# A change to a kernel

A Trainium2 kernel in raw Bass. Each change is traced through the code before it is run; then its result is given, and at the end why.

## The inputs

From the reference program:

~~~python
kernel_name = 'mk_adaln_d2_jaxref_r8_e86b7f'
~~~

The reference program's inputs, by name, type and shape:

~~~text
L0_attn_x: float32 [8, 1024, 128]
L0_attn_Wq: float32 [512, 128]
L0_attn_Wk: float32 [512, 128]
L0_attn_Wv: float32 [1024, 128]
L0_ffn_w_q: float32 [128, 2048]
L0_ffn_bn_gamma: float32 [2048]
L0_ffn_bn_beta: float32 [2048]
L0_ffn_keys: float32 [8, 32, 2, 128]
L0_ffn_down_embed: float32 [1024, 128]
L0_ffn_up_embed: float32 [1024, 128]
L0_c: float32 [8, 128]
L0_wmod: float32 [128, 768]
L1_attn_W_qkva: float32 [384, 128]
L1_attn_gamma: float32 [128]
L1_ffn_W_r: float32 [128, 128]
L1_ffn_W_k: float32 [128, 128]
L1_ffn_W_v: float32 [128, 128]
L1_ffn_mu_r: float32 [128]
L1_ffn_mu_k: float32 [128]
L1_c: float32 [8, 128]
L1_wmod: float32 [128, 768]
~~~

## The kernel

This version passes the check below. Parts that the changes do not touch are left out, as marked.

~~~python
from contextlib import ExitStack
import concourse.bass as bass
from concourse import mybir
P = 128
B, N, D = 8, 1024, 128
TB = N // P
TT = B * TB
# ... lines 8 to 14 stand in the diff
ACT = mybir.ActivationFunctionType
AX = mybir.AxisListType
F32 = mybir.dt.float32
F32R = mybir.dt.float32r
F16 = mybir.dt.float16
U16 = mybir.dt.uint16
U32 = mybir.dt.uint32
def spread(ap, axis, count):
    ap = ap.unsqueeze(axis)
    shape = list(ap.shape)
    shape[axis] = count
    return ap.broadcast_to(shape)
class Chain:
    def __init__(self, eng, sem, base):
        self.eng, self.sem, self.base, self.n = eng, sem, base, 0
# ... lines 30 to 33 left out
def build_modulation(nc, tag, cT, wmod, small_ident, mod, last_gate, ones, banks):
    with ExitStack() as ctx:
        c_sb = ctx.enter_context(nc.sbuf_tensor(f"c_sb{tag}", [P, B], F32))
        w_sb = ctx.enter_context(nc.sbuf_tensor(f"wmod_sb{tag}", [P, 6 * D], F32))
        e_sb = ctx.enter_context(nc.sbuf_tensor(f"e_sb{tag}", [P, 3, B], F32))
# ... lines 39 to 52 left out
        def part(k):
            return slice(k * 384, (k + 1) * 384)
# ... lines 55 to 60 left out
        def _(act):
            act.wait_ge(loaded, 48)
            nc.scalar.activation(e_sb[:, 0, :], c_sb[:], ACT.Exp, scale=-1.0).then_inc(exp_done, 1)
            for b in range(B):
                act.wait_ge(bank_full, 2 * b + 1)
                nc.scalar.activation(mod[:, 0:3, b, :], banks[b % 2][:, 0:384].rearrange("p (j d) -> p j d", j=3), ACT.Copy).then_inc(low_read, 1)
        @block.tensor
        def _(pe):
            pe.wait_ge(loaded, 48)
            pe.wait_ge(silu_ready, 1)
            for k in range(2):
                mm = nc.tensor.matmul(banks[0][0:B, k * 512:k * 512 + 384], e_sb[:, 1, :], w_sb[:, part(k)], start=True, stop=True)
            mm.then_inc(rows_full, 1)
# ... lines 74 to 81 left out
        def _(dve):
# ... lines 83 to 86 left out
            link(nc.vector.tensor_scalar(e_sb[:, 1, :], e_sb[:, 0, :], 1.0, None, ALU.add))
            link(nc.vector.reciprocal(e_sb[:, 2, :], e_sb[:, 1, :]))
            nc.vector.tensor_tensor(e_sb[:, 1, :], e_sb[:, 2, :], c_sb[:], ALU.mult).then_inc(silu_ready, 1)
            link(nc.vector.tensor_copy(pick[:], spread(id_sb[:], 2, P)))
            dve.wait_ge(rows_full, 1)
            link(nc.vector.tensor_copy(rows[:].rearrange("b (k j) -> b k j", k=2), banks[0][0:B, :].rearrange("b (k j) -> b k j", k=2)[:, :, 0:384]))
            for j in (1, 4):
                chunk = rows[:, j * D:(j + 1) * D]
                link(nc.vector.tensor_scalar(chunk, chunk, 1.0, None, ALU.add))
            for j in (2, 5):
                g = rows[:, j * D:(j + 1) * D]
                link(nc.vector.tensor_scalar(tmp[:, 0], g, 0.0, 2.0, ALU.is_ge, ALU.mult))
                link(nc.vector.scalar_tensor_tensor(tmp[:, 1], g, -1.0, g, ALU.mult, ALU.max))
                link(nc.vector.tensor_scalar(tmp[:, 1], tmp[:, 1], 0.25, None, ALU.max))
                gate_made = nc.vector.scalar_tensor_tensor(g, tmp[:, 0], -1.0, tmp[:, 1], ALU.add, ALU.mult)
# ... lines 102 to 104 left out
            for b in range(B):
                dve.wait_ge(bank_full, 2 * b + 2)
                chunks = banks[b % 2][:, 512:512 + 384].rearrange("p (j d) -> p j d", j=3)
                nc.vector.tensor_copy(mod[:, 3:5, b, :], chunks[:, 0:2]).then_inc(high_read, 1)
                nc.vector.tensor_copy(last_gate[:, b, :], chunks[:, 2]).then_inc(high_read, 1)
def build_attention(nc, x_dram, w_qk, wv, xt, mod, ident, ident_dram, half_neg, bank2, ring, obank, x_scratch):
    with ExitStack() as ctx:
        def sb(name, shape, dt=F32):
            return ctx.enter_context(nc.sbuf_tensor(name, shape, dt))
        def sem(name):
            return ctx.enter_context(nc.semaphore(name))
        w_qk_sb = sb("w_qk_sb", [P, H, 2 * R])
        wv_sb = sb("wv_sb", [P, H, D])
        h_tok = sb("h_tok", [P, TB, D])
        hT = sb("hT", [P, N])
        centred = sb("centred", [P, TB, D])
        stats = sb("stats", [P, 4, TB])
        q_hh = [sb(f"q_hh{i}", [P, N], F32R) for i in range(2)]
# ... lines 123 to 129 stand in the diff
        recip = sb("recip", [P, TB])
        acc = sb("acc", [P, TB, D])
        probs = sb("probs", [P, 2, TB, HALF])
        st = [bank2[i // 2][:, (i % 2) * HALF:(i % 2 + 1) * HALF] for i in range(4)]
        first_x_loaded = sem("first_x_loaded")
        x_loaded = sem("x_loaded")
        w_loaded = sem("w_loaded")
        var_ready = sem("var_ready")
        rstd_ready = sem("rstd_ready")
        h_ready = sem("h_ready")
        hT_ready = sem("hT_ready")
        ring_full = [sem(f"ring_full{r}") for r in range(2)]
# ... lines 142 to 179 stand in the diff
        def located(b, kind, ahead, *rest):
            b1 = b if isinstance(b, int) else 1
            return place[(kind, (b1 + ahead if kind == "t" else b1 * H + ahead), *rest)]
        def shift(b, value, per):
            return value if isinstance(b, int) else (b - 1) * per + value
        def bank_of(at):
            return at % 2
        def filled(b, at):
            return shift(b, at // 2 + 1, per_batch // 2)
        def released(b, at):
            kind, n = uses[at][0], uses[at][1]
            if kind == "t":
# ... lines 192 to 199 stand in the diff
        def batches(eng, body):
            body(0, True, False)
            with eng.Fori(1, B - 1) as b:
# ... lines 203 to 211 stand in the diff
            sp.dma_start(xt[:, 0:TB, :], x_dram[:, 0:TB, :]).then_inc(first_x_loaded, 16)
            sp.dma_start(w_qk_sb[:], w_qk).then_inc(w_loaded, 16)
            sp.dma_start(ident[:], ident_dram).then_inc(w_loaded, 16)
            sp.dma_start(wv_sb[:], wv).then_inc(w_loaded, 16)
            for b in range(1, B):
                sp.dma_start(xt[:, b * TB:(b + 1) * TB, :], x_dram[:, b * TB:(b + 1) * TB, :]).then_inc(x_loaded, 16)
            with sp.Fori(0, B) as b:
                sp.wait_ge(x_ready, b + 1)
                sp.dma_start(x_scratch[:, bass.ds(b * TB, TB), :], xt[:, bass.ds(b * TB, TB), :]).then_inc(x_stored, 16)
        @block.gpsimd
        def _(pool):
# ... lines 223 to 228 stand in the diff
            def second_k(g, h):
                pool.wait_ge(hi_ready, 6 * g + 6)
                if not (isinstance(g, int) and g < 2):
                    pool.wait_ge(st_full[3], 4 * (g - 1))
                nc.gpsimd.sem_inc(turns, 1)
                nc.gpsimd.tensor_copy(k_h1[h % 2][0:R, :], k_hl[h % 2][0:R, :].bitcast(F32)).then_inc(k2_ready, 1)
            def body(b, first, last):
                for h in range(H):
                    g = b * H + h
# ... lines 238 to 249 stand in the diff
        def _(act):
            def wait_full(b, at):
                act.wait_ge(ring_full[bank_of(at)], filled(b, at))
            def turned_h(b, ahead):
                for k in range(2):
                    at = located(b, "t", ahead, k)
                    wait_full(b, at)
                    nc.scalar.activation(hT[:, k * HALF:(k + 1) * HALF], ring[bank_of(at)][:], ACT.Copy).then_inc(hT_ready, 1)
            def q_and_k(b, h):
                s = h % 2
                if not (isinstance(b, int) and b * H + h < 2):
                    act.wait_ge(st_full[3], 4 * (b * H + h - 1))
                for k in range(2):
                    cols = slice(k * HALF, (k + 1) * HALF)
                    at = located(b, "p", h, k)
                    wait_full(b, at)
                    bank = ring[bank_of(at)]
# ... lines 267 to 280 stand in the diff
                    wait_full(b, at)
# ... lines 282 to 289 stand in the diff
                for h in range(H):
# ... lines 291 to 322 stand in the diff
                    link(nc.vector.tensor_reduce(mean, src, AX.X, ALU.add))
                    link(nc.vector.tensor_scalar(mean, mean, 1.0 / D, None, ALU.mult))
                elif n == 1:
                    link(nc.vector.tensor_tensor(centred[:], src, spread(mean, 2, D), ALU.subtract))
                elif n == 2:
                    link(nc.vector.tensor_tensor(h_tok[:], centred[:], centred[:], ALU.mult))
                elif n == 3:
                    link(nc.vector.tensor_reduce(total, h_tok[:], AX.X, ALU.add))
                elif n == 4:
# ... lines 332 to 350 stand in the diff
                s, g = h % 2, b * H + h
                if not (isinstance(b, int) and g < 2):
                    dve.wait_ge(st_full[3], 4 * (g - 1))
                for k in range(2):
                    cols = slice(k * HALF, (k + 1) * HALF)
                    bank = ring[bank_of(located(b, "p", h, k))]
                    dve.wait_ge(hi_ready, 6 * g + 3 * k + 3)
                    nc.vector.tensor_tensor(q_lm[s][0:R, cols], bank[0:R, :], q_hh[s][0:R, cols].bitcast(F32), ALU.subtract).then_inc(lo_ready, 1)
                    nc.vector.tensor_tensor(k_hl[s][R:P, cols], bank[R:P, :], k_hl[s][0:R, cols].bitcast(F32), ALU.subtract).then_inc(lo_ready, 1)
            def row_maxima(b, h, i):
                if i == 0 and not (isinstance(b, int) and b * H + h == 0):
                    dve.wait_ge(max_ready, b * H + h)
                for k in range(2):
                    at = located(b, "a", h, i, k)
                    wait_full(b, at)
                    nc.vector.tensor_reduce(maxes[:, i, k:k + 1], ring[bank_of(at)][:], AX.X, ALU.max).then_inc(rows_maxed, 1)
            def whole_max(b, h):
                g = b * H + h
                dve.wait_ge(rows_maxed, (g + 1) * 2 * TB + 1)
# ... lines 370 to 389 stand in the diff
            def body(b, first, last, base):
                link = Chain(dve, steps, base)
                for h in range(H):
                    more = not (last and h == H - 1)
                    for s in range(2 * TB):
                        if 3 <= s <= 10 and more:
# ... lines 396 to 404 stand in the diff
                            if h == 1:
                                second_norm(link, s - 11, b - 1, None)
                            elif s >= 13:
                                second_norm(link, s - 8, b - 1, 2 * b + 1)
                        if s >= 11 and h in (3, 4) and not last:
                            if h == 3:
                                first_norm(link, s - 11, b + 1, None)
                            elif s >= 13:
                                first_norm(link, s - 8, b + 1, 2 * b + 2)
                    if not (last and h >= H - 2):
# ... lines 415 to 422 stand in the diff
            q_and_k(0, 0)
            for i in range(TB):
                row_maxima(0, 0, i)
            whole_max(0, 0)
            q_and_k(0, 1)
            done = link.n
            dve.wait_ge(x_loaded, 16 * (B - 1))
            done += body(0, True, False, done)
            with dve.Fori(1, B - 1) as b:
                n = body(b, False, False, done + (b - 1) * STEPS_LOOP)
                assert n == STEPS_LOOP, n
# ... lines 434 to 442 stand in the diff
        @block.tensor
        def _(pe):
            pe.wait_ge(w_loaded, 48)
            pe.wait_ge(consts, 5)
            def take(b, at):
                if at >= 2:
                    sem_, count = released(b, at - 2)
                    pe.wait_ge(sem_, count + 1)
                return ring[bank_of(at)]
            def give(at, instruction):
                instruction.then_inc(ring_full[bank_of(at)], 1)
            def turn_h(b, ahead):
                pe.wait_ge(h_ready, b + ahead + 1)
                for k in range(2):
                    at = located(b, "t", ahead, k)
                    bank = take(b, at)
                    for i in range(4):
                        mm = nc.tensor.transpose(bank[:, i * P:(i + 1) * P], h_tok[:, 4 * k + i, :], ident[:])
                    give(at, mm)
            def q_and_k(b, h, batch):
                pe.wait_ge(hT_ready, 2 * batch + 3)
                for k in range(2):
# ... lines 465 to 478 stand in the diff
                    pe.wait_ge(lo_ready, (b * H + h) * 4 + 5)
                for k in range(2):
                    at = located(b, "a", h, i, k)
                    bank = take(b, at)
                    give(at, nc.tensor.matmul(bank[:], q_hh[s][:, i * P:(i + 1) * P], k_hl[s][:, k * HALF:(k + 1) * HALF], start=True, stop=True))
            def turn_max(b, h):
                pe.wait_ge(max_ready, b * H + h + 1)
                for k in range(2):
                    at = located(b, "r", h, k)
                    bank = take(b, at)
                    for i in range(4):
                        mm = nc.tensor.matmul(bank[0:1, i * P:(i + 1) * P], row_max[:, 4 * k + i:4 * k + i + 1], ident_r[:], start=True, stop=True)
                    give(at, mm)
            def scores(b, h, s):
                g, w, half, i = b * H + h, h % 2, s // TB, s % TB
                if s == 0:
                    pe.wait_ge(neg_ready, 2 * g + 3)
                    pe.wait_ge(k2_ready, g + 1)
                if not (isinstance(g, int) and g == 0 and s < 4):
                    pe.wait_ge(st_free[s % 4], 4 * g + s // 4 + 1)
# ... lines 499 to 517 stand in the diff
                    for s in range(2 * TB):
# ... lines 519 to 547 stand in the diff
    with ExitStack() as ctx:
        def sb(name, shape, dt=F32):
            return ctx.enter_context(nc.sbuf_tensor(name, shape, dt))
        def sem(name):
            return ctx.enter_context(nc.semaphore(name))
        wq_sb = sb("pk_wq", [P, G, P])
# ... lines 554 to 582 left out
        def _(sp):
            for dst, src in ((wq_sb, "w_q"), (wqT, "w_qT"), (keysT, "keysT"), (gamma, "bn_gamma"), (beta, "bn_beta")):
                sp.dma_start(dst[:], a[src]).then_inc(loaded, 16)
            for dst, src in expert_loads:
                sp.dma_start(dst[:], a[src]).then_inc(experts_loaded, 16)
            sp.wait_ge(experts_loaded, 64)
        @block.scalar
        def _(act):
            act.wait_ge(experts_loaded, 64)
            nc.scalar.activation(low_iota[:], count[:], ACT.Copy).then_inc(consts_made, 1)
            nc.scalar.activation(high_iota[:], spread(count[:, 0:8], 2, 2), ACT.Copy).then_inc(consts_made, 1)
            nc.scalar.activation(slot_iota[:], spread(count[:, 0:SLOTS], 2, P), ACT.Copy).then_inc(consts_made, 1)
            nc.scalar.activation(mask_w[:], half_mask[:], ACT.Copy, scale=W_SCALE).then_inc(consts_made, 1)
# ... lines 596 to 600 left out
        def _(dve):
            link = Chain(dve, steps, 0)
            nc.vector.tensor_reduce(tile_sum[:], hc[:].rearrange("p t d -> p d t"), AX.X, ALU.add).then_inc(tile_sum_ready, 1)
            dve.wait_ge(sum_done, 1)
            nc.vector.tensor_scalar(mean_b[:], banks[0][:, 0:D], 1.0 / ntok, None, ALU.mult).then_inc(mean_ready, 1)
            dve.wait_ge(mean_ready, 1)
            for b in range(B):
                tiles = slice(b * TB, (b + 1) * TB)
                nc.vector.tensor_tensor(hc[:, tiles, :], hc[:, tiles, :], spread(mean_b[:], 1, TB), ALU.subtract).then_inc(hc_ready, 1)
            dve.wait_ge(sum_done, 2)
            link(nc.vector.tensor_scalar(mean_col[:], banks[1][:, 0:1], 1.0 / ntok, None, ALU.mult))
# ... lines 612 to 614 left out
            nc.vector.tensor_scalar(cov[:], banks[0][:, 0:D], 1.0 / ntok, None, ALU.mult).then_inc(cov_ready, 1)
            for k in range(4):
                groups = slice(4 * k, 4 * k + 4)
                dve.wait_ge(wc_full, k + 1)
                nc.vector.tensor_tensor(prod[:], banks[2 + k % 2][:].rearrange("p (g d) -> p g d", g=4), wqT[:, groups, :], ALU.mult).then_inc(wc_read, 1)
                dve.wait_ge(wc_read, k + 1)
                link(nc.vector.tensor_reduce(var[:, 0, groups], prod[:], AX.X, ALU.add))
            nc.vector.tensor_scalar(var[:, 1, :], var[:, 0, :], BN_EPS, None, ALU.add).then_inc(var_ready, 1)
            dve.wait_ge(rstd_ready, 1)
            link(nc.vector.tensor_tensor(var[:, 3, :], var[:, 2, :], gamma[:], ALU.mult))
            nc.vector.tensor_tensor(keys_s[:], keysT[:], spread(var[:, 3, :], 2, NK), ALU.mult).then_inc(keys_ready, 1)
# ... lines 626 to 629 left out
        def _(pe):
# ... lines 631 to 634 left out
            for g in range(G):
                mm = nc.tensor.matmul(wide[0:1, 512 + g * NK:512 + (g + 1) * NK], beta[:, g:g + 1], keysT[:, g, :], start=True, stop=True)
            mm.then_inc(bias_done, 1)
            pe.wait_ge(mean_ready, 1)
            for t in range(TT):
                if t % TB == 0:
                    pe.wait_ge(hc_ready, t // TB + 1)
                mm = nc.tensor.matmul(banks[0][:, 0:D], hc[:, t, :], hc[:, t, :], start=(t == 0), stop=(t == TT - 1))
            mm.then_inc(gram_done, 1)
            pe.wait_ge(cov_ready, 1)
            for k in range(4):
                if k >= 2:
                    pe.wait_ge(wc_read, k - 1)
                for g in range(4):
                    mm = nc.tensor.matmul(banks[2 + k % 2][:, g * D:(g + 1) * D], wq_sb[:, 4 * k + g, :], cov[:], start=True, stop=True)
                mm.then_inc(wc_full, 1)
            pe.wait_ge(keys_ready, 1)
            for g in range(G):
                mm = nc.tensor.matmul(wide[:, g * NK:(g + 1) * NK], wqT[:, g, :], keys_s[:, g, :], start=True, stop=True)
            mm.then_inc(tables_done, 1)
# ... lines 655 to 658 left out
def build_experts(nc, x2, x_scratch, hc, ident, ones, banks, wide, w_eff, sim_bias, mean_col, low_iota, high_iota, slot_iota, mask_w, downT, up):
    with ExitStack() as ctx:
        def sb(name, shape, dt=F32):
            return ctx.enter_context(nc.sbuf_tensor(name, shape, dt))
        def sem(name):
            return ctx.enter_context(nc.semaphore(name))
        low_hot = sb("low_hot", [P, P, P], F16)
        hcT = sb("hcT", [P, 2 * P])
        hT = sb("pk_hT", [P, 2 * P])
# ... lines 668 to 688 left out
        turns = sem("ex_turns")
# ... lines 690 to 692 left out
        hT_ready = sem("ex_hT")
# ... lines 694 to 719 left out
        def _(act):
            def front(u):
                act.wait_ge(turned_h, u + 1)
                nc.scalar.activation(hcT[:], h_bank[:, 0:2 * P], ACT.Copy).then_inc(hT_ready, 1)
                nc.scalar.activation(hT[:], h_bank[:, 0:2 * P], ACT.Identity, bias=mean_col[:]).then_inc(hT_ready, 1)
                for q in range(2):
                    act.wait_ge(sims_full, 2 * u + q + 1)
                    nc.scalar.activation(sims[:, q].rearrange("p s h k -> p (s h k)"), sim_bank[q][:], ACT.Copy).then_inc(sims_read, 1)
            def exponentials(u):
# ... lines 729 to 731 left out
                nc.scalar.activation(to_turn[:, 0:2, :], chosen_u[:, 1:3, :], ACT.Copy).then_inc(cast_done, 1)
            def turned_ids(u):
                act.wait_ge(turned, u + 1)
                nc.scalar.activation(ids[:], spread(turn_bank[:, 0:256].rearrange("p (s t) -> p s t", s=2), 3, 2), ACT.Copy).then_inc(ids_ready, 1)
                for q in range(2):
                    nc.scalar.activation(parts[:, 0, :, q], turn_bank[:, 256:384], ACT.Copy, scale=mask_w[:, q:q + 1]).then_inc(coarse_ready, 1)
# ... lines 738 to 742 left out
            def back(u):
                act.wait_ge(out_full, u + 1)
                nc.scalar.activation(hc[:, bass.ds(2 * u, 2), :], turn_bank[:, 0:256].rearrange("p (q d) -> p q d", q=2), ACT.Copy, scale=1.0 / W_SCALE).then_inc(out_read, 1)
            nc.scalar.sem_inc(out_read, 1)
# ... lines 747 to 763 left out
        def _(dve):
            x_top, y_top = top[:, 0], top[:, 1]
            x_id, y_id = (top_i[:, s].rearrange("p g k -> p k g") for s in range(2))
            def front(u, base):
# ... lines 768 to 770 left out
                for q in range(2):
                    for s in range(2):
                        for h in range(H):
                            last = nc.vector.max(top[:, s, q * H + h, :], sims[:, q, s, h, :])
# ... lines 775 to 792 left out
                for g in range(2 * H):
                    last = nc.vector.max_index(best_i[:, :, g], best[:, g, :], cand[:, g, :])
# ... lines 795 to 815 left out
            def one_hots(u, base):
# ... lines 817 to 828 left out
                for part in range(2):
                    last = nc.vector.tensor_tensor(value_hot[:, :, part, :].rearrange("p t (e q) -> p t e q", q=2), high_hot[:],
# ... lines 831 to 852 left out
        def _(pe):
            def front(u):
                for q in range(2):
                    src = hc[:, 2 * u + q, :] if isinstance(u, int) else hc_stage[:, q, :]
                    mm = nc.tensor.transpose(h_bank[:, q * P:(q + 1) * P], src, ident[:])
# ... lines 858 to 864 left out
            def activations(u):
                pe.wait_ge(hT_ready, 2 * u + 2)
                for k in range(2):
                    for e in range(4):
                        col = (4 * k + e) * P
                        mm = nc.tensor.matmul(wide[k][:, e * 2 * P:(e + 1) * 2 * P], downT[:, col:col + P], hT[:], start=True, stop=True)
                    mm.then_inc(g_full, 1)
            def turn(u):
# ... lines 873 to 876 left out
                for s in range(3):
                    mm = nc.tensor.transpose(turn_bank[:, s * P:(s + 1) * P], to_turn[:, s, :], ident[:])
                mm.then_inc(turned, 1)
            def expert_weights(u):
                pe.wait_ge(hots_ready, 2 * u + 2)
                pe.wait_ge(g_ready, 2 * u + 2)
                for t in range(P):
                    col = 512 * (t // 32 % 2) + 16 * (t % 32)
                    for part in range(2):
                        mm = nc.tensor.matmul(wide[t // 64][:, col:col + 16], low_hot[:, t, :], value_hot[:, t, part, :],
# ... lines 887 to 889 left out
            def combine(u):
# ... lines 891 to 896 left out
                for q in range(2):
                    for e in range(8):
                        mm = nc.tensor.matmul(turn_bank[:, q * D:(q + 1) * D], z[:, e, q, :], up[:, e, :], start=(e == 0), stop=(e == 7))
# ... lines 900 to 925 left out
def build_second_layer(nc, a, xt, hc, gate0, mod, gate1, ident, half_neg, ring, obank, wide, out):
    with ExitStack() as ctx:
        def sb(name, shape, dt=F32):
            return ctx.enter_context(nc.sbuf_tensor(name, shape, dt))
        def sem(name):
            return ctx.enter_context(nc.semaphore(name))
        w_qkva = sb("w_qkva", [P, 3 * D])
        w_rkv = sb("w_rkv", [P, 3, D])
        cols = sb("cols", [P, 4])
# ... lines 935 to 937 left out
        centred = {r: sb(f"l1_centred_{r}", [P, TB, D]) for r in ("scan", "mix")}
        h_tok = {r: sb(f"l1_h_{r}", [P, TB, D]) for r in ("scan", "mix")}
# ... lines 940 to 951 left out
        consts = sem("l1_consts")
# ... lines 953 to 987 left out
        def half(k):
# ... lines 989 to 999 left out
        def _(pool):
# ... lines 1001 to 1006 left out
            def rstd(which, n):
# ... lines 1008 to 1063 left out
        def _(dve):
            def tiles_of(t, b):
                return t[:, bass.ds(b * TB, TB), :]
            def row(m, b):
                return spread(m[:, bass.ds(b, 1), :].rearrange("p o d -> p (o d)"), 1, TB)
            def centre(link, which, b):
                c, st, src = centred[which], stats[which], tiles_of(xt, b)
# ... lines 1071 to 1165 left out
        def _(pe):
            def turn(bank, src, tiles):
                for i, t in enumerate(tiles):
                    mm = nc.tensor.transpose(bank[:, i * P:(i + 1) * P], src(t), ident[:])
# ... lines 1170 to 1235 left out
def build(nc, args, out):
    with ExitStack() as ctx:
        def sb(name, shape, dt=F32):
            return ctx.enter_context(nc.sbuf_tensor(name, shape, dt))
        bank2 = [ctx.enter_context(nc.psum_tensor(f"bank2_{i}", [P, N], F32)) for i in range(2)]
        ring = [ctx.enter_context(nc.psum_tensor(f"ring{i}", [P, 512], F32)) for i in range(2)]
        obank = [ctx.enter_context(nc.psum_tensor(f"obank{i}", [P, 512], F32)) for i in range(2)]
        xt = sb("xt", [P, TT, D])
        gate0 = sb("gate0", [P, B, D])
        ident = sb("ident_sb", [P, P])
# ... lines 1246 to 1251 left out
        with nc.sbuf_tensor("mod0", [P, 5, B, D], F32) as mod:
# ... lines 1253 to 1256 left out
        with ExitStack() as experts:
            def ex(name, shape, dt=F32):
                return experts.enter_context(nc.sbuf_tensor(name, shape, dt))
# ... lines 1260 to 1269 left out
        mod = sb("mod1", [P, 5, B, D])
# ... lines 1271 to 1311 left out
~~~

## The check

Each version is built for the chip and then run in the instruction-level simulator with its race detector on. The run must end, and the outputs must be finite and agree with the reference within bounds. A version can fail by a data race, a semaphore race, a deadlock, NaN or inf, wrong values, a read of memory that it has not written, or a refusal by the build. The simulator fills memory that was never written with NaN and refuses most reads of bytes that still belong to an earlier tile. The race detector takes semaphore waits and drains, with what follows from them, as order. Queue order serves between TensorE's matmuls and transposes, except in the row-tile case below; on another engine it does not order a compute instruction's write after an earlier compute instruction's read, whatever the distance. It also counts as data races, when nothing orders them, two engines on one PSUM bank and 32-partition quadrant, reads included; two matmuls from different row tiles of one tiling mode into one bank and quadrant; and two Pool instructions in which different Q7 cores both read or both write the same 16 partitions, the cores being counted from each operand's start partition. A wait on an engine's compute instruction covers its earlier compute instructions. Most reads of SBUF or PSUM bytes last written under another tensor's name are refused, padding included.

## Change 1, to the kernel above

~~~diff
--- before.py
+++ after.py
@@ -8,7 +8,9 @@
 H, R = 8, 64
 G = 16
 NK, TOPK = 32, 8
-STEPS_LOOP = 79
+STEPS_LOOP = 47
+LAG = 3
+OUT_1, OUT_0 = (5, 6), (13, 14)
 LN_EPS, BN_EPS, NORM_EPS = 1e-5, 1e-5, 1e-12
 HALF = N // 2
 ALU = mybir.AluOpType
@@ -123,7 +125,13 @@
         q_lm = [sb(f"q_lm{i}", [R + 1, N], F32R) for i in range(2)]
         k_hl = [sb(f"k_hl{i}", [P, N], F32R) for i in range(2)]
         k_h1 = [sb(f"k_h1{i}", [R + 1, N], F32R) for i in range(2)]
-        v_one = [sb(f"v_one{i}", [P, TB, D + 1]) for i in range(2)]
+        turns_m = sb("turns_m", [P, B, P])
+        turn_now = sb("turn_now", [P, P])
+        shift_col = sb("shift_col", [P, 2, B])
+        x1_next = sb("x1_next", [P, TB, D])
+        x1 = sb("x1", [P, TB, D])
+        w_out = [sb(f"w_out{i}", [P, D + 1]) for i in range(2)]
+        sums = [sb(f"sums{i}", [P, HALF]) for i in range(2)]
         maxes = sb("maxes", [P, TB, 2])
         row_max = sb("row_max", [P, TB], F32R)
         ident_r = sb("ident_r", [P, P], F32R)
@@ -142,38 +150,53 @@
         hi_ready = sem("hi_ready")
         lo_ready = sem("lo_ready")
         k2_ready = sem("k2_ready")
-        v_ready = sem("v_ready")
+        w_ready = sem("w_ready")
+        turns_made = sem("turns_made")
+        turn_ready = sem("turn_ready")
+        x1_made = sem("x1_made")
+        x1_ready = sem("x1_ready")
+        product_done = sem("product_done")
+        sum_read = sem("sum_read")
         rows_maxed = sem("rows_maxed")
         max_ready = sem("max_ready")
         neg_ready = sem("neg_ready")
         st_full = [sem(f"st_full{r}") for r in range(4)]
         st_free = [sem(f"st_free{r}") for r in range(4)]
-        o_full = [sem(f"o_full{r}") for r in range(2)]
-        o_read = [sem(f"o_read{r}") for r in range(2)]
+        o_read = sem("o_read")
         x_ready = sem("x_ready")
         x_stored = sem("x_stored")
         h2_ready = sem("h2_ready")
         consts = sem("attn_consts")
         steps = sem("attn_steps")
         turns = sem("turns")
-        primed = [hT_ready, lo_ready, v_ready, rows_maxed, neg_ready, *st_free, *o_read]
+        primed = [hT_ready, lo_ready, w_ready, rows_maxed, neg_ready, *st_free, o_read]
         def iteration_uses(b, h):
             g, last = b * H + h, b == B - 1
+            more = not (last and h == H - 1)
             found = []
-            if not (last and h == H - 1):
-                found += [("a", g + 1, i, k) for i in range(TB) for k in range(2)]
-                found += [(kind, g + 1, k) for kind in "vr" for k in range(2)]
-            if h == H - 2 and not last:
-                found += [("t", b + 1, k) for k in range(2)]
+            for s in range(2 * TB):
+                if 3 <= s <= 10 and more:
+                    found += [("a", g + 1, s - 3, k) for k in range(2)]
+                if s in OUT_1 and g > 0:
+                    found += [("o", g - 1, 2 + OUT_1.index(s))]
+                if s == 11 and more:
+                    found += [("w", g + 1)]
+                if s == 12 and more:
+                    found += [("r", g + 1, k) for k in range(2)]
+                if s == 13 and h == H - 2 and not last:
+                    found += [("t", b + 1, k) for k in range(2)]
+                if s in OUT_0:
+                    found += [("o", g, OUT_0.index(s))]
             if not (last and h >= H - 2):
                 found += [("p", g + 2, k) for k in range(2)]
             return found
         uses = [("t", 0, 0), ("t", 0, 1), ("p", 0, 0), ("p", 0, 1)]
         uses += [("a", 0, i, k) for i in range(TB) for k in range(2)]
-        uses += [("v", 0, 0), ("v", 0, 1), ("r", 0, 0), ("r", 0, 1), ("p", 1, 0), ("p", 1, 1)]
+        uses += [("w", 0), ("r", 0, 0), ("r", 0, 1), ("p", 1, 0), ("p", 1, 1)]
         for b_ in range(B):
             for h_ in range(H):
                 uses += iteration_uses(b_, h_)
+        uses += [("o", B * H - 1, 2), ("o", B * H - 1, 3)]
         place = {key: n for n, key in enumerate(uses)}
         per_batch = place[("r", 3 * H, 0)] - place[("r", 2 * H, 0)]
         assert per_batch % 2 == 0
@@ -192,8 +215,10 @@
                 return hT_ready, shift(b, 2 * n + uses[at][2] + 1, 2)
             if kind == "p":
                 return lo_ready, shift(b, 4 * n + 2 * uses[at][2] + 2, 4 * H)
-            if kind == "v":
-                return v_ready, shift(b, 2 * n + uses[at][2] + 1, 2 * H)
+            if kind == "w":
+                return w_ready, shift(b, n + 1, H)
+            if kind == "o":
+                return o_read, shift(b, 8 * n + 2 * uses[at][2] + 2, 8 * H)
             if kind == "a":
                 return rows_maxed, shift(b, 2 * TB * n + 2 * uses[at][2] + uses[at][3] + 1, 2 * TB * H)
             return neg_ready, shift(b, 2 * n + uses[at][2] + 1, 2 * H)
@@ -203,9 +228,7 @@
                 body(b, False, False)
             body(B - 1, False, True)
         def product_at(s):
-            if s >= 10:
-                return 0, 0, s - 10
-            return (1, 1, s - 2) if s >= 2 else (1, 0, s + 6)
+            return (1, s + 2 * TB - LAG) if s < LAG else (0, s - LAG)
         block = ctx.enter_context(nc.Block())
         @block.sync
         def _(sp):
@@ -223,6 +246,12 @@
             for s in primed:
                 nc.gpsimd.sem_inc(s, 1)
             pool.wait_ge(consts, 5)
+            def turn_of(b):
+                nc.gpsimd.sem_inc(turns, 1)
+                nc.gpsimd.tensor_copy(turn_now[:], turns_m[:, bass.ds(b, 1), :].rearrange("p o d -> p (o d)")).then_inc(turn_ready, 1)
+            def keys_of(i):
+                nc.gpsimd.sem_inc(turns, 1)
+                nc.gpsimd.tensor_copy(x1[:, i, :], x1_next[:, i, :]).then_inc(x1_ready, 1)
             def rstd(n):
                 pool.wait_ge(var_ready, n)
                 nc.gpsimd.tensor_tensor(stats[:, 3, :], stats[:, 2, :], half_neg[:, 0:TB], ALU.pow).then_inc(rstd_ready, 1)
@@ -238,12 +267,27 @@
                     for s in range(2 * TB):
                         if s == 4 and not (last and h == H - 1):
                             second_k(g + 1, h + 1)
+                        if s == 5 and h == H - 1 and not last:
+                            pool.wait_ge(ring_full[bank_of(located(b, "w", h))], filled(b, located(b, "w", h)))
+                            turn_of(b + 1)
+                        behind, at = product_at(s)
+                        if at >= TB and ((h == H - 1 and not behind and not last) or (h == 0 and behind and not first)):
+                            now = b if behind else b + 1
+                            if at == TB:
+                                pool.wait_ge(x1_made, now + 1)
+                            pool.wait_ge(product_done, (now * H - 1) * 2 * TB + at + 1)
+                            keys_of(at - TB)
                         if not first and h == 2 and s == 1:
                             rstd(2 * b + 1)
                         if not last and h == 4 and s == 1:
                             rstd(2 * b + 2)
             rstd(1)
             second_k(0, 0)
+            pool.wait_ge(turns_made, 1)
+            turn_of(0)
+            pool.wait_ge(x1_made, 1)
+            for i in range(TB):
+                keys_of(i)
             batches(pool, body)
             rstd(2 * B)
         @block.scalar
@@ -267,14 +311,18 @@
                     nc.scalar.activation(q_hh[s][0:R, cols], bank[0:R, :], ACT.Copy).then_inc(hi_ready, 1)
                     nc.scalar.activation(k_hl[s][0:R, cols], bank[R:P, :], ACT.Copy).then_inc(hi_ready, 1)
                     nc.scalar.activation(q_hh[s][R:P, cols], bank[0:R, :], ACT.Copy).then_inc(hi_ready, 1)
-            def v_out(b, h):
+            def output_weights(b, h):
+                if not (isinstance(b, int) and b * H + h < 2):
+                    wait_full(b, located(b, "o", h - 2, 3))
+                at = located(b, "w", h)
+                wait_full(b, at)
+                nc.scalar.activation(w_out[h % 2][:, 0:D], ring[bank_of(at)][:, 0:D], ACT.Copy).then_inc(w_ready, 1)
+            def sums_out(b, h, half):
                 g = b * H + h
-                if not (isinstance(b, int) and g < 2):
-                    act.wait_ge(o_full[1], 4 * (g - 1))
-                for k in range(2):
-                    at = located(b, "v", h, k)
-                    wait_full(b, at)
-                    nc.scalar.activation(v_one[h % 2][:, 4 * k:4 * k + 4, 0:D], ring[bank_of(at)][:].rearrange("p (m d) -> p m d", m=4), ACT.Copy).then_inc(v_ready, 1)
+                if not (isinstance(g, int) and g == 0):
+                    wait_full(b, located(b, "o", h - 1, 2 * half + 1))
+                act.wait_ge(product_done, 2 * TB * g + TB * half + TB)
+                nc.scalar.activation(sums[half][:], obank[half][:], ACT.Copy).then_inc(sum_read, 1)
             def negated_max(b, h):
                 for k in range(2):
                     at = located(b, "r", h, k)
@@ -282,8 +330,8 @@
                     nc.scalar.activation(q_lm[h % 2][R:R + 1, k * HALF:(k + 1) * HALF], ring[bank_of(at)][0:1, :], ACT.Copy, scale=-1.0).then_inc(neg_ready, 1)
             def exponentials(b, h, s):
                 g, half, i = b * H + h, s // TB, s % TB
-                if i == 0 and not (isinstance(b, int) and g == 0):
-                    act.wait_ge(o_full[1], 2 * (2 * g + half) - 2)
+                if s % 4 == 0 and not (isinstance(b, int) and g == 0):
+                    act.wait_ge(product_done, 2 * TB * (g - 1) + s + 4)
                 act.wait_ge(st_full[s % 4], 4 * g + s // 4 + 1)
                 nc.scalar.activation(probs[:, half, i, :], st[s % 4], ACT.Exp).then_inc(st_free[s % 4], 1)
             def body(b, first, last):
@@ -291,32 +339,40 @@
                     more = not (last and h == H - 1)
                     for s in range(2 * TB):
                         exponentials(b, h, s)
+                        if s == 3 and not (first and h == 0):
+                            sums_out(b, h - 1, 1)
+                        if s == 11:
+                            sums_out(b, h, 0)
                         if s == 11 and more:
-                            v_out(b, h + 1)
+                            output_weights(b, h + 1)
                         if s == 12 and more:
                             negated_max(b, h + 1)
-                        if s == 14 and h == H - 2 and not last:
+                        if s == 13 and h == H - 2 and not last:
                             turned_h(b, 1)
                     if not (last and h >= H - 2):
                         q_and_k(b, h + 2)
             act.wait_ge(consts, 5)
             turned_h(0, 0)
             q_and_k(0, 0)
-            v_out(0, 0)
+            act.wait_ge(turns_made, 1)
+            output_weights(0, 0)
             negated_max(0, 0)
             q_and_k(0, 1)
             batches(act, body)
+            sums_out(B - 1, H - 1, 1)
         @block.vector
         def _(dve):
             nc.vector.memset(half_neg[:], -0.5).then_inc(consts, 1)
             for t in k_h1:
                 nc.vector.memset(t[R:R + 1, :].bitcast(F32), 1.0).then_inc(consts, 1)
-            for t in v_one:
-                nc.vector.memset(t[:, :, D:D + 1], 1.0).then_inc(consts, 1)
+            dve.wait_ge(w_loaded, 48)
+            for t in w_out:
+                nc.vector.tensor_copy(t[:, D:D + 1], ident[:, P - 1:P]).then_inc(consts, 1)
             dve.wait_ge(consts, 5)
             def wait_full(b, at):
                 dve.wait_ge(ring_full[bank_of(at)], filled(b, at))
-            def norm_step(link, n, src, dst, scale, shift, count, ready, before_dst=None):
+            def norm_step(link, n, src, dst, scale, shift, count, ready, before_dst=None, keep=False):
+                normed = x1_next[:] if keep else centred[:]
                 mean, total, var, rstd = (stats[:, j, :] for j in range(4))
                 if n == 0:
                     nc.vector.sem_inc(turns, 1)
@@ -332,19 +388,30 @@
                     nc.vector.tensor_scalar(var, total, 1.0 / D, LN_EPS, ALU.mult, ALU.add).then_inc(var_ready, 1)
                 elif n == 5:
                     dve.wait_ge(rstd_ready, count)
-                    link(nc.vector.tensor_tensor(centred[:], centred[:], spread(rstd, 2, D), ALU.mult))
+                    link(nc.vector.tensor_tensor(normed, centred[:], spread(rstd, 2, D), ALU.mult))
                 elif n == 6:
-                    link(nc.vector.tensor_tensor(centred[:], centred[:], scale, ALU.mult))
+                    link(nc.vector.tensor_tensor(centred[:], normed, scale, ALU.mult))
+                    if keep:
+                        nc.vector.memset(x1_next[:, :, D - 1:D], 1.0).then_inc(x1_made, 1)
                 else:
                     if before_dst is not None:
                         dve.wait_ge(*before_dst)
                     nc.vector.tensor_tensor(dst, centred[:], shift, ALU.add).then_inc(ready, 1)
+            def output_turns(link):
+                last = ident[:, P - 1:P]
+                diag = spread(ident[:], 1, B)
+                link(nc.vector.tensor_tensor(acc[:], diag, mod[:, 0], ALU.mult))
+                link(nc.vector.tensor_reduce(shift_col[:, 0, :], acc[:], AX.X, ALU.add))
+                link(nc.vector.tensor_scalar(shift_col[:, 1, :], mod[:, 1, :, D - 1], last, -1.0, ALU.mult, ALU.mult))
+                link(nc.vector.tensor_tensor(turns_m[:], diag, mod[:, 1], ALU.mult))
+                link(nc.vector.tensor_tensor(turns_m[:, :, 0:D - 1], turns_m[:, :, 0:D - 1], spread(shift_col[:, 1, :], 2, D - 1), ALU.add))
+                nc.vector.tensor_copy(turns_m[:, :, D - 1], shift_col[:, 0, :]).then_inc(turns_made, 1)
             def tiles_of(b):
                 return xt[:, bass.ds(b * TB, TB), :] if not isinstance(b, int) else xt[:, b * TB:(b + 1) * TB, :]
             def row(j, b):
                 return spread(mod[:, j, bass.ds(b, 1), :].rearrange("p o d -> p (o d)"), 1, TB)
             def first_norm(link, n, b, count):
-                norm_step(link, n, tiles_of(b), h_tok[:], row(1, b), row(0, b), count, h_ready)
+                norm_step(link, n, tiles_of(b), h_tok[:], row(1, b), row(0, b), count, h_ready, keep=True)
             def second_norm(link, n, b, count):
                 norm_step(link, n, tiles_of(b), tiles_of(b), row(4, b), row(3, b), count, h2_ready, (x_stored, 16 * b + 16))
             def q_and_k(b, h):
@@ -370,20 +437,21 @@
                 if not (isinstance(b, int) and g == 0):
                     dve.wait_ge(neg_ready, 2 * g + 1)
                 nc.vector.tensor_tensor(row_max[:], maxes[:, :, 0], maxes[:, :, 1], ALU.max).then_inc(max_ready, 1)
-            def gather_output(link, g, h, half, j):
-                u, tile = 2 * g + half, 4 * half + j
-                dve.wait_ge(o_full[j % 2], 2 * u + j // 2 + 1)
-                o = obank[j % 2]
-                link(nc.vector.reciprocal(recip[:, tile:tile + 1], o[:, D:D + 1]))
-                if h % H == 0:
-                    out = nc.vector.tensor_scalar(acc[:, tile, :], o[:, 0:D], recip[:, tile:tile + 1], None, ALU.mult)
-                else:
-                    dve.wait_ge(o_read[j % 2], 2 * u + j // 2 + 1)
-                    out = nc.vector.scalar_tensor_tensor(acc[:, tile, :], o[:, 0:D], recip[:, tile:tile + 1], acc[:, tile, :], ALU.mult, ALU.add)
-                out.then_inc(o_read[j % 2], 1)
+            def gather_output(link, b, h, c):
+                g, at = b * H + h, located(b, "o", h, c)
+                wait_full(b, at)
+                o = ring[bank_of(at)][:, 0:2 * (D + 1)].rearrange("p (j d) -> p j d", j=2)
+                link(nc.vector.reciprocal(recip[:, 2 * c:2 * c + 2], o[:, :, D]))
+                if h % H != 0:
+                    dve.wait_ge(o_read, 8 * (g - 1) + 2 * c + 3)
+                for j in range(2):
+                    t = 2 * c + j
+                    if h % H == 0:
+                        nc.vector.tensor_scalar(acc[:, t, :], o[:, j, 0:D], recip[:, t:t + 1], None, ALU.mult).then_inc(o_read, 1)
+                    else:
+                        nc.vector.scalar_tensor_tensor(acc[:, t, :], o[:, j, 0:D], recip[:, t:t + 1], acc[:, t, :], ALU.mult, ALU.add).then_inc(o_read, 1)
             def residual(link, b):
-                for r in range(2):
-                    dve.wait_ge(o_read[r], (b + 1) * (4 * H) + 1)
+                dve.wait_ge(o_read, (b + 1) * (8 * H) + 1)
                 link(nc.vector.tensor_tensor(acc[:], acc[:], row(2, b), ALU.mult))
                 nc.vector.tensor_tensor(tiles_of(b), tiles_of(b), acc[:], ALU.add).then_inc(x_ready, 1)
                 dve.wait_ge(x_ready, b + 1)
@@ -396,9 +464,10 @@
                             row_maxima(b, h + 1, s - 3)
                             if s == 10:
                                 whole_max(b, h + 1)
-                        behind, half, i = product_at(s)
-                        if i % 2 == 1 and not (first and h < behind):
-                            gather_output(link, b * H + h - behind, h - behind, half, i // 2)
+                        if s in OUT_1 and not (first and h == 0):
+                            gather_output(link, b, h - 1, 2 + OUT_1.index(s))
+                        if s in OUT_0:
+                            gather_output(link, b, h, OUT_0.index(s))
                         if s == 9 and h == 0 and not first:
                             residual(link, b - 1)
                         if s >= 11 and h in (1, 2) and not first:
@@ -415,8 +484,8 @@
                         q_and_k(b, h + 2)
                 return link.n
             link = Chain(dve, steps, 0)
-            dve.wait_ge(w_loaded, 48)
             link(nc.vector.tensor_copy(ident_r[:], ident[:]))
+            output_turns(link)
             dve.wait_ge(first_x_loaded, 16)
             for n in range(8):
                 first_norm(link, n, 0, 1)
@@ -434,9 +503,8 @@
             done += (B - 2) * STEPS_LOOP
             done += body(B - 1, False, True, done)
             link = Chain(dve, steps, done)
-            gather_output(link, B * H - 1, H - 1, 0, 3)
-            for j in range(4):
-                gather_output(link, B * H - 1, H - 1, 1, j)
+            for c in (2, 3):
+                gather_output(link, B - 1, H - 1, c)
             residual(link, B - 1)
             for n in range(8):
                 second_norm(link, n, B - 1, 2 * B)
@@ -465,14 +533,12 @@
                     at = located(b, "p", h, k)
                     bank = take(b, at)
                     give(at, nc.tensor.matmul(bank[:], w_qk_sb[:, h % H, :], hT[:, k * HALF:(k + 1) * HALF], start=True, stop=True))
-            def v_of(b, h):
-                for k in range(2):
-                    at = located(b, "v", h, k)
-                    bank = take(b, at)
-                    for i in range(4):
-                        t = 4 * k + i
-                        mm = nc.tensor.matmul(bank[:, i * D:(i + 1) * D], hT[:, t * P:(t + 1) * P], wv_sb[:, h % H, :], start=True, stop=True)
-                    give(at, mm)
+            def weights_of(b, h):
+                at = located(b, "w", h)
+                bank = take(b, at)
+                if h % H == 0:
+                    pe.wait_ge(turn_ready, b + h // H + 1)
+                give(at, nc.tensor.matmul(bank[:, 0:D], turn_now[:], wv_sb[:, h % H, :], start=True, stop=True))
             def score_rows(b, h, i):
                 s = h % 2
                 if i == 0:
@@ -499,19 +565,25 @@
                 keys, queries = slice(i * P, (i + 1) * P), slice(half * HALF, (half + 1) * HALF)
                 nc.tensor.matmul(st[s % 4], k_hl[w][:, keys], q_hh[w][:, queries], start=True, stop=False)
                 nc.tensor.matmul(st[s % 4], k_h1[w][:, keys], q_lm[w][:, queries], start=False, stop=True).then_inc(st_full[s % 4], 1)
-            def products(g, h, half, i):
-                u, j = 2 * g + half, i // 2
-                if i == 0:
-                    for r in range(4):
-                        pe.wait_ge(st_free[r], 2 * u + 3)
-                    pe.wait_ge(v_ready, 2 * g + 3)
-                if i % 2 == 0:
-                    pe.wait_ge(o_read[j % 2], 2 * u + j // 2 + 1)
-                cols = slice(j * P, (j + 1) * P)
-                for m in range(4 * (i % 2), 4 * (i % 2) + 4):
-                    mm = nc.tensor.matmul(obank[j % 2][:, 0:D + 1], probs[:, half, m, cols], v_one[h % 2][:, m, :], start=(m == 0), stop=(m == TB - 1))
-                if i % 2 == 1:
-                    mm.then_inc(o_full[j % 2], 1)
+            def product(b, h, s):
+                g, half, i = b * H + h, s // TB, s % TB
+                pe.wait_ge(st_free[s % 4], 4 * g + s // 4 + 2)
+                if i == 0 and not (isinstance(g, int) and g == 0):
+                    pe.wait_ge(sum_read, 2 * g + half - 1)
+                if h == 0 and half == 0:
+                    pe.wait_ge(x1_ready, TB * b + i + 1)
+                nc.tensor.matmul(obank[half][:], x1[:, i, :], probs[:, half, i, :], start=(i == 0), stop=(i == TB - 1)).then_inc(product_done, 1)
+            def outputs(b, h, c):
+                g, half = b * H + h, c // 2
+                at = located(b, "o", h, c)
+                bank = take(b, at)
+                if c % 2 == 0:
+                    pe.wait_ge(sum_read, 2 * g + half + 1)
+                    pe.wait_ge(w_ready, g + 2)
+                for j in range(2):
+                    cols = slice((2 * (c % 2) + j) * P, (2 * (c % 2) + j + 1) * P)
+                    mm = nc.tensor.matmul(bank[:, j * (D + 1):(j + 1) * (D + 1)], sums[half][:, cols], w_out[h % 2][:], start=True, stop=True)
+                give(at, mm)
             def body(b, first, last):
                 for h in range(H):
                     more = not (last and h == H - 1)
@@ -519,29 +591,33 @@
                         scores(b, h, s)
                         if 3 <= s <= 10 and more:
                             score_rows(b, h + 1, s - 3)
-                        behind, half, i = product_at(s)
+                        behind, at = product_at(s)
                         if not (first and h < behind):
-                            products(b * H + h - behind, h - behind, half, i)
+                            product(b, h - behind, at)
+                        if s in OUT_1 and not (first and h == 0):
+                            outputs(b, h - 1, 2 + OUT_1.index(s))
                         if s == 11 and more:
-                            v_of(b, h + 1)
+                            weights_of(b, h + 1)
                         if s == 12 and more:
                             turn_max(b, h + 1)
                         if s == 13 and h == H - 2 and not last:
                             turn_h(b, 1)
+                        if s in OUT_0:
+                            outputs(b, h, OUT_0.index(s))
                     if not (last and h >= H - 2):
                         q_and_k(b, h + 2, b + (h + 2) // H)
             turn_h(0, 0)
             q_and_k(0, 0, 0)
             for i in range(TB):
                 score_rows(0, 0, i)
-            v_of(0, 0)
+            weights_of(0, 0)
             turn_max(0, 0)
             q_and_k(0, 1, 0)
             batches(pe, body)
-            for i in (6, 7):
-                products(B * H - 1, H - 1, 0, i)
-            for i in range(TB):
-                products(B * H - 1, H - 1, 1, i)
+            for s in range(LAG):
+                product(B - 1, H - 1, product_at(s)[1])
+            for c in (2, 3):
+                outputs(B - 1, H - 1, c)
 def build_product_key_table(nc, a, hc, ones, half_neg, ident, banks, wide, w_eff, sim_bias, mean_col,
                             expert_loads, count, half_mask, low_iota, high_iota, slot_iota, mask_w):
     ntok = TT * P
~~~

### Trace

1. Hunks in order.
- STEPS_LOOP goes 79 to 47; LAG, OUT_1 and OUT_0 are new.
- `v_one` gives way to `turns_m`, `turn_now`, `shift_col`, `x1_next`, `x1`, `w_out`, `sums`.
- Semaphores `v_ready` and `o_full` go; `w_ready`, `turns_made`, `turn_ready`, `x1_made`, `x1_ready`, `product_done`, `sum_read` and a single `o_read` arrive.
- The ring order gains "w" (one entry) and "o" (four per head).
- `released` and `product_at` are redefined.
- Pool gains `turn_of` and `keys_of`.
- ACT gains `output_weights` and `sums_out`, and gates `exponentials` by `product_done`.
- DVE gains `output_turns` and `keep`; `gather_output` reads the ring.
- PE gains `weights_of`, `product`, `outputs`. `obank` now holds [d, query] sums.

2. Is the algebra right? A normalised row sums to zero, so x1[127] = -(sum of the others). `turns_m` is diag(scale), minus scale[127] in row 127 for columns 0..126, with shift in column 127. The -1.0 times `last` term is nonzero only on partition 127. The "w" matmul gives row d = scale[d]Wv[d] - scale[127]Wv[127], and row 127 = shift·Wv. Column 127 of x1 is set to 1.0, so row 127 of the sums holds the softmax denominator, and column D of `w_out` is `ident[:, P-1:P]`, which picks it. The +1 on scale was already applied to rows j = 1 and 4. Values agree up to fp32 rounding.

3. Shapes. `acc` [P,8,128] fits [P,B,P] since TB = B = 8. The product is K=128, N=512, one bank. `outputs` writes 2 x 129 = 258 columns of one bank; the second start=True clears bits but keeps data, as the Trainium skill says in its PSUM page, and neither pair accumulates. Tile 2c+j equals 4*half+2*(c%2)+j. Matmul operands are both F32. Pool touches SBUF only.

4. Does the step count meet the assert? Gathers: 4 links per head, 32 per batch. Residual 1, each norm 2+1+1+1+0+1+1+0 = 7, two norms 14. The sum is 47. The new memset uses `x1_made`, not a link.

5. Does PE issue in `uses` order? Within s both go a, o(2,3), w, r, t, o(0,1), then p at the end. Prologue: t, p, a, w, r, p. Tail: o(63,2), o(63,3). A middle batch has 8*(16+4+1+2)+2+16 = 202 entries, even, so bank parity repeats. Negative heads: `located(b,"o",-1,c)` gives g=7 for the symbolic b, and -1%8 = 7, -1%2 = 1 keep the accumulate branch and the `w_out` slot right.

6. Release counts. "w": n+1, plus 1 in `take`, equals prime plus n+1 copies. "o": 8n+2c+2 plus 1; gathers run 0,1,2,3 with two increments each. For g=0, c=0 that is 3 = prime+2. `outputs` waits `w_ready` g+2, the copy for g. The first real `w_ready` increment depends on `turn_ready`, which Pool makes after its priming, so no early meeting.

7. `probs` reuse: exp s%4==0 waits `product_done` 16(g-1)+s+4, covering products s..s+3 of g-1. `product` waits `st_free` 4g+s//4+2 = prime plus this exp. Correct at g=0 (2) and g=9, s=7 (39).

8. `obank` reuse: start waits `sum_read` 2g+half-1, the read of (g-1, half). `sums_out` waits 16g+8*half+8 products; half 0 ends at PE s=10, half 1 at the next head's s=2, and ACT asks at s=11 and s=3. `sums[half]` is rewritten after o(g-1, 2*half+1) is full. `w_out[h%2]` is rewritten after o(h-2,3), which PE gives at s=6. ACT and PE therefore share no live bank and quadrant.

9. Can `x1` be overwritten while a product reads it? Pool waits `product_done` (now*H-1)*16+at+1: for now=1, at=8, that is 121, product 8 of head 7, the last reader of tile 0. Tiles 0..4 follow at s=11..15, tiles 5..7 at s=0..2 of the next batch. PE reads them behind `x1_ready` 8b+i+1.

10. Can `x1_next` be overwritten while Pool copies it? DVE's n=5 falls at h=4, s=13. Before that DVE waited for o(b,0,0), which PE issued after products that waited on all eight `x1_ready` counts of batch b. That orders the write. The memset follows the linked read of n=6, so it cannot overtake it.

11. `turn_now`: Pool rewrites at h=7, s=5 after w of head 7 is full (PE h=6, s=11); `weights_of(b, 8)` waits `turn_ready` b+2. Batch 0 waits 1. Both match.

12. DVE hazards. `recip[:, 2c:2c+2]` is rewritten before the explicit `o_read` wait. Is the older scalar read ordered? The linked reciprocal of a later gather covers earlier DVE instructions; the ring wait also carries PE's earlier `o_read` wait. `acc` accumulation waits 8(g-1)+2c+3, exactly the previous head's pair. At head 0, the residual's `x_ready` wait precedes s=13. The use of `acc` as scratch in `output_turns` is closed by links.

13. Deadlock walk. PE r1 at s=12 needs w released: ACT does it after exp 11 and `sums_out(h,0)`, whose scores and product 7 are issued already. t0 at s=13 needs r0, released after exp 12. o0 at h=6 needs t0, released after exp 13 (score 13 is issued first); this matches ACT's move from s=14 to 13. p needs o(0), o(1), gathered by DVE at s=13 and 14. At h=7 Pool does `second_k` at s=4, before any keys wait, so PE's next scores have `k2_ready`. Prologue: PE w needs Pool's `turn_of(0)`, which needs `hi_ready` 6 and `turns_made`, both upstream. No cycle appears.

14. `consts`: 1+2+2 = 5; the ident read follows `w_loaded` 48. hT is rewritten after t is full, later than the last old p on PE.

15. Space: new tensors 17992 bytes, `v_one` frees 8256, growth 9736. Printed live tensors come to 166728 bytes against about 212992. Lines 1246-1251 are left out, but even another 32 KiB tensor fits. PSUM stays at eight banks.

16. Weighing: no fault was met. The riskiest new access is Pool's rewriting of `x1` across the batch edge, closed by `pool.wait_ge(product_done, (now * H - 1) * 2 * TB + at + 1)`. The remaining risk lies in unprinted parts such as `Chain`. The forecast is that the version should pass.

Verdict before the run: it passes the check (chance of passing: 84 in 100).

### Result

The version passed the check. It also gave the right result on a Trainium2 chip.

## Why change 1 passed

A near version deadlocked:

~~~text
DeadlockException: Deadlock detected!
simulate(): machine quiescent with 10 timeline(s) still parked — deadlock:
  Core 0: ACT waits for PE, PE waits for ACT.
  The program has branches, so an instruction said to be still to come may never run.
  Core 0: ACT is stuck at I-950 (Activation, kernel.py:336): st_full2 (Sem133) is 27 and must be >= 28. PE I-5643 (Matmult, kernel.py:567) would add 1, but comes 4 instructions after I-5638, where PE is stuck; 68 more instructions would add to it.
[cut]
~~~

From that version to this one:

~~~diff
--- before.py
+++ after.py
@@ -348,5 +348,5 @@
                         if s == 12 and more:
                             negated_max(b, h + 1)
-                        if s == 14 and h == H - 2 and not last:
+                        if s == 13 and h == H - 2 and not last:
                             turned_h(b, 1)
                     if not (last and h >= H - 2):
~~~

The tightest place is head `H - 2`, where the new output uses share the ring with the transposes. At s = 13 the order is t0, t1, o0. In PE's `take`, a use waits for the release of `at - 2`, so o0 waits until ACT has copied t0 to `hT`. PE issues o0 before it issues score 14. ACT must therefore copy t0 before it waits for that score, which `if s == 13 and h == H - 2 and not last:` ensures.

With `s == 14`, ACT runs `exponentials(b, h, 14)` first. The message shows `st_full2` at 27 where 28 is needed. From `4 * g + s // 4 + 1`, slot 2 at s = 14 gives g = 6, which is head `H - 2` of batch 0. PE, four instructions short of that score, is likely in the `take` of o0; the message does not name its wait.

The old kernel also had `s == 14`. Its outputs went to `obank`, and the first ring use after t was p, which PE issued after all sixteen scores of the head. Moving outputs into the ring removed that slack. The rule comes from the code: two in-order instruction streams must not each put the other's needed step behind their own wait.

The trace in hindsight. Step 13 decided it: it placed t0's release after exp 13, with score 13 already issued, and tied this to ACT's move from 14 to 13. Recounted and correct are 47 chain steps, 202 ring uses per batch, the count 121 for `x1`, and 9736 bytes of growth. Step 16 calls the `x1` rewrite the riskiest access, while the near run shows the t0 release to be the tighter one; the steps cover both. The body of `Chain` is left out: step 4 rests on `link` counting one step per call, and steps 10 and 12 rest on `link` waiting for its instruction. The pass settles that doubt, and the space for the unprinted tensors, for this version in the check. The chip run separately shows the right result there.

To carry over. When outputs move into a ring of banks that other work already shares, walk each use's release at `at - 2` against both engines' issue order, especially in the one head with extra uses. The releasing engine must not wait first for something issued after that use.
